# A change to a kernel

A Trainium2 kernel in raw Bass. Each change is traced through the code before it is run; then its result is given, and at the end why.

## The inputs

From the reference program:

~~~python
kernel_name = 'mk_flamingo_gated_d2_seqx_r4_414dc5'
~~~

The reference program's inputs, by name, type and shape:

~~~text
x: float32 [8, 112, 256]
ctx_768: float32 [8, 375, 192]
g_xattn: float32 [2]
g_ffn: float32 [2]
L0_xattn_Wq: float32 [256, 256]
L0_xattn_bq: float32 [256]
L0_xattn_Wk: float32 [192, 256]
L0_xattn_bk: float32 [256]
L0_xattn_Wv: float32 [192, 256]
L0_xattn_bv: float32 [256]
L0_xattn_Wo: float32 [256, 256]
L0_xattn_bo: float32 [256]
L0_ffn_ln_gamma: float32 [256]
L0_ffn_ln_beta: float32 [256]
L0_ffn_abel_w: float32 [256, 256]
L0_ffn_abel_b: float32 [256]
L0_ffn_moe_gate_w: float32 [256, 8]
L0_ffn_moe_gate_b: float32 [8]
L0_ffn_ew1: float32 [8, 256, 512]
L0_ffn_eb1: float32 [8, 512]
L0_ffn_ew2: float32 [8, 512, 256]
L0_ffn_eb2: float32 [8, 256]
L0_ffn_gens: float32 [3, 256, 256]
L0_ffn_gc_w: float32 [512, 1]
L0_ffn_gc_b: float32 [1]
L1_xattn_Wq: float32 [256, 1024]
L1_xattn_Wk: float32 [192, 1024]
L1_xattn_Wv: float32 [192, 1024]
L1_xattn_Wo: float32 [1024, 256]
L1_xattn_bo: float32 [256]
L1_xattn_q_down: float32 [256, 32]
L1_xattn_q_up: float32 [32, 1024]
L1_xattn_q_alpha: float32 [1]
L1_xattn_k_down: float32 [192, 32]
L1_xattn_k_up: float32 [32, 1024]
L1_xattn_k_alpha: float32 [1]
L1_xattn_v_down: float32 [192, 32]
L1_xattn_v_up: float32 [32, 1024]
L1_xattn_v_alpha: float32 [1]
L1_xattn_o_down: float32 [1024, 32]
L1_xattn_o_up: float32 [32, 256]
L1_xattn_o_alpha: float32 [1]
L1_xattn_Wk_ipa: float32 [192, 1024]
L1_xattn_Wv_ipa: float32 [192, 1024]
L1_ffn_Wg_s: float32 [512, 256]
L1_ffn_Wu_s: float32 [512, 256]
L1_ffn_Wd_s: float32 [256, 512]
L1_ffn_Wg: float32 [8, 512, 256]
L1_ffn_Wu: float32 [8, 512, 256]
L1_ffn_Wd: float32 [8, 256, 512]
L1_ffn_Wr: float32 [8, 256]
L1_ffn_rb: float32 [8]
~~~

## The kernel

This version passes the check below. Parts that the changes do not touch are left out, as marked.

~~~python
from contextlib import ExitStack
import concourse.bass as bass
from concourse import mybir
F32 = mybir.dt.float32
F16 = mybir.dt.float16
U32 = mybir.dt.uint32
ALU = mybir.AluOpType
ACT = mybir.ActivationFunctionType
AX = mybir.AxisListType
B, S, C = 8, 112, 256
KV, CKV = 375, 192
H = 16
# ... lines 13 to 20 left out
WS = 64.0
CLAMP = 10000.0
EPS = 1e-5
IPA = 4
# ... lines 25 to 27 left out
OS = 16.0
NP = H // 2
SQ, DEG = 2, 8
# ... lines 31 to 47 left out
PIECE = 512
# ... lines 49 to 100 left out
def build(nc, a, out):
    ctx = ExitStack()
    with ctx:
        def sb(name, shape, dt=F32):
            return ctx.enter_context(nc.sbuf_tensor(name, shape, dt))
        def sem(name):
            return ctx.enter_context(nc.semaphore(name))
        X = sb("X", [S, B, C])
        Y = sb("Y", [S, B, C])
# ... lines 110 to 128 left out
        SC = flat[0:S, 4100:4100 + 4 * KV].rearrange("p (a j n) -> p a j n", a=2, j=2)
# ... lines 130 to 167 left out
        SB_, TB_, OBK, GB = pb[0:2], pb[2:4], pb[4:6], pb[6:8]
# ... lines 169 to 191 left out
        BLK = E * PIECE
# ... lines 193 to 204 left out
        ST1, at = ST[:, 1, :], 0
# ... lines 206 to 230 left out
        earlier = rs(112, E * E).rearrange("p (e f) -> p e f", e=E)
# ... lines 232 to 263 left out
        def bc(ap, shape):
            return ap.broadcast_to(shape)
        names = """x_in small_in ident_set ones_col const_set ones_set below_set eyes_set
            tanh_done lora_scale
            merge_mm merge_added merge_hi merge_lo w1_in chunk_hi chunk_lo
# ... lines 269 to 278 left out
        for n in """s_mm0 qz_done0 mx_done0 clip_done0 exp_done0 t_mm0 hi_done0 pv_mm0 g_mm0 g_hi0 g_free0 r_done0 o_rd0
                s_mm1 mx_done1 exp_done1 t_mm1 hi_done1 lo_done1 pv_mm1 g_mm1 g_hi1 g_free1 r_done1 o_rd1
# ... lines 281 to 317 left out
        LORA_CHUNKS = len(lora_parts)
        chunks1 = []
        for j, (c0, w, dst) in enumerate(lora_parts):
            rows = slice(2 * RANK, 3 * RANK) if j < 2 else slice(RANK, 2 * RANK)
            chunks1.append((3 * RANK, w, a["lora"][:, c0:c0 + w], dst, [(rows, 0, w, dst[rows, :])], []))
        def context_cut(dst, j):
            hi = dst[:, 0, j * 2048:(j + 1) * 2048]
            return hi, [(slice(0, 128), 0, 1024, dst[:, 1, j * 2048:j * 2048 + 1024]),
                        (slice(K2, 128), 1024, 1024, hi[K2:128, 1024:2048])]
# ... lines 327 to 329 left out
        F0 = len(chunks0)
        def staged(n, c0, w):
            if F0 <= n < F0 + LORA_CHUNKS:
                home = (merge_at[0], merge_at[1], ZF[:, 1024:2048])[(n - F0) % 3]
                return home[0:chunks[n][0], c0:c0 + w]
            if n < F0:
# ... lines 336 to 338 left out
            o = (n - F0 - LORA_CHUNKS + 1) * 2048
            return flat[0:chunks[n][0], o + c0:o + c0 + w]
        def chunks_sync(sp, first, last):
            for n in range(first, last):
                if n >= F0 + STAGES:
                    sp.wait_ge(s["chunk_lo"], n - STAGES + 1)
                elif n >= F0:
                    sp.wait_ge(s["chunk_lo"], F0)
                sp.dma_start(staged(n, 0, chunks[n][1]), chunks[n][2]).then_inc(landing(n)[0], 16)
        def landing(n):
            if n >= F0:
                return s["chunk_in"][(n - F0) % STAGES], 16 * (4, 4, 8)[(n - F0) % STAGES] + 16 * ((n - F0) // STAGES + 1)
# ... lines 351 to 360 left out
        def merge_homes(h):
            c = slice(h * 1024, (h + 1) * 1024)
            hi, lo = merge_cut[h % 2]
            homes = [(hi, w1_dram[:, 0, c])]
# ... lines 365 to 368 left out
        def merge_product(pe, p):
            if p == 0:
                pe.wait_ge(s["chunk_lo"], F0 + LORA_CHUNKS)
            else:
                pe.wait_ge(s["merge_added"], p)
            for at, dn, up in factor_pairs(p):
                mm = pe.matmul(pb[5][:, at:at + up.shape[1]], dn, up, start=True, stop=True)
# ... lines 376 to 386 left out
        def merge_hi(act, h):
# ... lines 388 to 390 left out
            act.activation(merge_cut[h % 2][0], merge_at[h % 2], ACT.Copy, scale=WS).then_inc(s["merge_hi"], 1)
        def merge_lo(dve, h):
            dve.wait_ge(s["merge_hi"], h + 1)
            hi, lo = merge_cut[h % 2]
            rows = slice(0, 128)
            if h in (3, 5):
                rows, lo = slice(K2, 128), hi
            dve.scalar_tensor_tensor(lo[rows], merge_at[h % 2][rows], WS, hi[rows], ALU.mult, ALU.subtract)\
# ... lines 399 to 419 left out
        PRODUCTS = [[p for p in range(16) if product_step(p) == i] for i in range(NT + 4)]
        HIGHS = [[h for h in range(8) if product_step(2 * h + 1) + 1 == i] for i in range(NT + 4)]
        LOWS = [[h for h in range(8) if product_step(2 * h + 1) + 2 == i] for i in range(NT + 4)]
        def cut_hi(act, n):
            rows, cols, src, hi, lo, lora = chunks[n]
            chunk_arrived(act, n)
            act.activation(hi, staged(n, 0, cols), ACT.Copy,
                           scale=WS if n not in plain else 1.0).then_inc(s["chunk_hi"], 1)
        def lo_pieces(n):
            rows, cols, src, hi, lo, lora = chunks[n]
            return lo if isinstance(lo, list) else [(slice(0, rows), 0, cols, lo)]
        def cut_lo(dve, n, j):
            part, c0, w, dst = lo_pieces(n)[j]
            if j == 0:
                dve.wait_ge(s["chunk_hi"], n + 1)
            x = dve.scalar_tensor_tensor(dst, staged(n, c0, w)[part], WS if n not in plain else 1.0,
                                         chunks[n][3][part, c0:c0 + w], ALU.mult, ALU.subtract)
            if j == len(lo_pieces(n)) - 1:
                x.then_inc(s["chunk_lo"], 1)
        def chunks_vector(dve, first, last):
            for n in range(first, last):
                for j in range(len(lo_pieces(n))):
                    cut_lo(dve, n, j)
        def chunks_scalar(act, first, last):
            for n in range(first, last):
                cut_hi(act, n)
        plain = {n for n in range(F0) if chunks[n][1] == 4 * KV}
# ... lines 447 to 453 stand in the diff
                dve.wait_ge(nn_, B * use)
            for b in range(B):
                dve.bn_stats(stats[:, b, :], src[:, b, :]).then_inc(st_, 1)
            dve.wait_ge(st_, B * (use + 1))
            for b in range(B):
# ... lines 459 to 464 stand in the diff
                                  ALU.subtract, ALU.mult).then_inc(nn_, 1)
        def reciprocal_root(dve, small, root, sets, batches):
            sm_ = s["ln_small"]
            of = [lnc[:, i, 0:sets, batches] for i in range(LN_SMALL)]
            dve.wait_ge(s["ln_sqrt"], root)
            dve.reciprocal(of[2], of[1]).then_inc(sm_, 1)
            dve.wait_ge(sm_, small + 1)
            dve.tensor_tensor(of[3], of[2], of[2], ALU.mult).then_inc(sm_, 1)
            dve.wait_ge(sm_, small + 2)
            dve.tensor_tensor(of[4], of[3], of[0], ALU.mult).then_inc(sm_, 1)
            dve.wait_ge(sm_, small + 3)
            dve.tensor_scalar(of[5], of[4], -0.5, 1.5, ALU.mult, ALU.add).then_inc(sm_, 1)
            dve.wait_ge(sm_, small + 4)
            dve.tensor_tensor(of[6], of[5], of[2], ALU.mult).then_inc(sm_, 1)
            dve.wait_ge(sm_, small + 5)
        def norm_scalar(act, r):
            use = FREE_NORM[r]
            act.wait_ge(s["ln_small"], SMALL0[use] + 1)
            act.activation(lnc[:, 1, 0, :], lnc[:, 0, 0, :], ACT.Sqrt).then_inc(s["ln_sqrt"], 1)
        EDGE_PARTS = (slice(0, B - 1), slice(B - 1, B))
        def edge_sets(l):
            return 1 if l else 2
        def edge_small(l, part):
            return SMALL0[EDGE_NORM[l]] + part * (edge_sets(l) + 5)
        def edge_stats(dve, l, b):
            use = EDGE_NORM[l]
            if b == 0:
                dve.wait_ge(s["ln_norm"], B * use)
            dve.bn_stats(stats[:, b, :], X[:, b, :]).then_inc(s["ln_stats"], 1)
# ... lines 494 to 509 left out
        def edge_centre(dve, first, last):
            for b in range(first, last):
                dve.scalar_tensor_tensor(Z[:, b, :], X[:, b, :], mv[:, b, 0:1], gam[:, 0, :], ALU.subtract, ALU.mult)\
# ... lines 513 to 518 left out
        def edge_once(dve, first, last, done):
            for b in range(first, last):
                dve.tensor_scalar(Y[:, b, :], X[:, b, :], mv[:, b, 0:1], lnc[:, 6, 0, b:b + 1], ALU.subtract, ALU.mult)\
# ... lines 522 to 530 left out
        def edge_turn_tensor(pe, l, n):
# ... lines 532 to 536 left out
            for j, (k, b) in enumerate((k, b) for k in ks for b in range(b0, b0 + w)):
                mm = pe.transpose(pb[n % 4][:, j * S:(j + 1) * S], (Y if l else Z)[:, b, k * 128:(k + 1) * 128],
                                  identf[0:S, 0:S])
            mm.then_inc(s["ln_tmm"], 1)
        def edge_turn_scalar(act, l, n):
            i, src, hi, _ = edge_turn_at(l, n)
            act.wait_ge(s["ln_tmm"], i + 1)
            act.activation(hi, src, ACT.Copy).then_inc(s["ln_thi"], 1)
        def edge_turn_vector(dve, l, n):
            i, src, hi, lo = edge_turn_at(l, n)
            dve.wait_ge(s["ln_thi"], i + 1)
            dve.scalar_tensor_tensor(lo, src, 1.0, hi, ALU.mult, ALU.subtract).then_inc(s["ln_tlo"], 1)
# ... lines 549 to 551 left out
        def turn_tensor(pe, r, src, ready):
            for n, (k, g) in enumerate(GROUPS):
# ... lines 554 to 558 left out
                for j in range(4):
                    mm = pe.transpose(turn_bank(r, i)[:, j * S:(j + 1) * S], src[:, 4 * g + j, k * 128:(k + 1) * 128],
# ... lines 561 to 564 left out
        def turn_scalar(act, r):
            for n, (k, g) in enumerate(GROUPS):
                i = TURN0[r] + n
                act.wait_ge(s["ln_tmm"], i + 1)
                act.activation(xT[:, 0, k, g * HT:(g + 1) * HT], turn_bank(r, i)[:, 0:HT], ACT.Copy)\
                   .then_inc(s["ln_thi"], 1)
        def turn_vector(dve, r):
            for n, (k, g) in enumerate(GROUPS):
                i = TURN0[r] + n
                dve.wait_ge(s["ln_thi"], i + 1)
                dve.scalar_tensor_tensor(xT[:, 1, k, g * HT:(g + 1) * HT], turn_bank(r, i)[:, 0:HT], 1.0,
                                         xT[:, 0, k, g * HT:(g + 1) * HT], ALU.mult, ALU.subtract)\
# ... lines 577 to 618 left out
        def front_done(L, bv, bs, which):
            F, U, _, _ = counts(L)
# ... lines 621 to 642 left out
        def attention_tensor(pe, L):
# ... lines 644 to 651 left out
            def unit(kind, u, n, ns, bv, bs, behind=1):
# ... lines 653 to 679 left out
                elif u[0] == "i":
                    pe.wait_ge(g_free, front_done(L, bv, bs, "q"))
                    for h in range(H):
                        dst = bank[0:S, h * 2 * IPA:(h + 1) * 2 * IPA].rearrange("p (q j) -> p q j", q=2)
                        for qa in range(2):
                            mm = pe.matmul(dst, qz[:, bs % 2, qa, h, :], KI[:, :, h // 2, bass.ds(bv * IPA, IPA)],
# ... lines 686 to 781 left out
            if l == 0:
                pe.wait_ge(s["chunk_lo"], NC0)
# ... lines 784 to 800 left out
        QSCALE = {0: -0.25 / WS, 1: 0.125 / WS}
# ... lines 802 to 806 left out
        def attention_scalar(act, L):
            l = L.index
            g_mm, g_hi = s[f"g_mm{l}"], s[f"g_hi{l}"]
            def unit(kind, u, n, ns, bv, bs):
# ... lines 811 to 814 left out
                if u[0] == "q" and l == 0:
                    act.activation(qu[:, bs % 2, 0, :, :], bank[:, 0:2 * S].rearrange("p (t n) -> p t n", t=2),
                                   ACT.Copy, scale=QSCALE[0]).then_inc(g_hi, 1)
                elif u[0] == "q":
                    for side, (r, dst) in enumerate(q_cuts(L, u, bs)):
                        x = act.activation(dst(0), bank[r, 0:4 * S].rearrange("p (t n) -> p t n", t=4),
                                           ACT.Copy, scale=QSCALE[1])
                        if side:
                            x.then_inc(g_hi, 1)
                elif u[0] == "k":
                    act.activation(kT[bs % 2][0][:, u[1], 0:L.keys], bank[:, 0:L.keys], ACT.Copy,
                                   scale=1.0 / WS).then_inc(g_hi, 1)
                elif u[0] == "v":
                    m = min(CHUNK, L.keys - u[1] * CHUNK)
                    act.activation(V[0:m, bs % 2, 0, u[1], u[2] * 512:u[2] * 512 + L.vw], bank[0:m, 0:L.vw],
                                   ACT.Copy, scale=1.0 / WS).then_inc(g_hi, 1)
                else:
                    g = u[1]
                    act.activation(OT[:, 0, g * L.qt:(g + 1) * L.qt, :],
                                   bank[:, 0:L.qt * S].rearrange("p (t n) -> p t n", t=L.qt), ACT.Copy,
                                   scale=OS if l else 1.0)\
                       .then_inc(g_hi, 1)
            def exps(bv, bs, p, j):
# ... lines 838 to 844 left out
                src = SC[:, st % 2, j, :] if l == 0 else SB_[j][0:S, 0:L.keys]
                c = 2 * (st % 2) + j
                if l == 0:
                    act.activation(P_[:, st % 2, j, :], src, ACT.Exp, bias=nm[:, c:c + 1], scale=-1.0)\
                        .then_inc(s["exp_done0"], 1)
                    return
                act.activation(P_[:, st % 2, j, 0:L.keys], src, ACT.Exp, bias=nm[:, c:c + 1], scale=1.0,
                               accum_out=sums[:, bs % 2, h:h + 1]).then_inc(s["exp_done1"], 1)
            def hi(i, st):
# ... lines 854 to 856 left out
                act.activation(PT[:, st % 2, :, 0, :] if l else PT0[:, st % 2, :, :], TP2[0:CHUNK, :, 0:NCH * S], ACT.Copy)\
# ... lines 858 to 861 left out
            def batch(where, bv, bs):
                todo = unit_numbers(L, where, bv, bs)
                for p in range(NP):
                    if bs or p >= 1:
                        hi(bv * NP + p - 1, bs * NP + p - 1)
# ... lines 867 to 887 left out
            hi(B * NP - 1, B * NP - 1)
# ... lines 889 to 898 left out
        def attention_vector(dve, L):
            l = L.index
            g_mm, g_hi, g_free = s[f"g_mm{l}"], s[f"g_hi{l}"], s[f"g_free{l}"]
            step = ALU.mult, ALU.subtract
            F, U, _, _ = counts(L)
            EARLIER, ALL = 2 * F + (B - 2) * U, 2 * F + (B - 2) * U + 2 * len(L.out)
            TAIL = ALL - len(L.out)
            def unit(kind, u, n, ns, nh, bv, bs):
# ... lines 907 to 915 left out
                elif u[0] == "q":
                    for r, dst in q_cuts(L, u, bs):
                        x = dve.scalar_tensor_tensor(dst(1), bank[r, 0:4 * S].rearrange("p (t n) -> p t n", t=4),
                                                     QSCALE[1], dst(0), *step)
                elif u[0] == "k":
                    x = dve.scalar_tensor_tensor(kT[bs % 2][1][:, u[1], 0:L.keys], bank[:, 0:L.keys], 1.0 / WS,
                                                 kT[bs % 2][0][:, u[1], 0:L.keys], *step)
                elif u[0] == "v":
                    m = min(CHUNK, L.keys - u[1] * CHUNK)
                    c = slice(u[2] * 512, u[2] * 512 + L.vw)
                    x = dve.scalar_tensor_tensor(V[0:m, bs % 2, 1, u[1], c], bank[0:m, 0:L.vw], 1.0 / WS,
                                                 V[0:m, bs % 2, 0, u[1], c], *step)
                elif u[0] == "w":
                    x = dve.tensor_scalar(V0[0:CHUNK, bs % 2, u[1], :, 0:16],
                                          bank[0:CHUNK, 0:C].rearrange("p (h d) -> p h d", h=H), 1.0 / WS, None,
# ... lines 931 to 937 left out
                elif u[0] == "o":
                    xb = X[:, bass.ds(bv, 1), :]
                    x = dve.scalar_tensor_tensor(xb, bank[0:S, 0:C].rearrange("p (a n) -> p a n", a=1),
                                                 tgs[:, l:l + 1], xb, ALU.mult, ALU.add)
                else:
# ... lines 943 to 945 left out
                    dve.tensor_reduce(sc, bank[0:S, 0:H * 2 * IPA].rearrange("p (h q j) -> p h j q", h=H, q=2),
                                      AX.X, ALU.add).then_inc(s["ipa_sc1"], 1)
                    dve.wait_ge(s["ipa_sc1"], bv + 1)
                    dve.tensor_reduce(si[:, 0, :], sc, AX.X, ALU.max).then_inc(s["ipa_m1"], 1)
                    dve.wait_ge(s["ipa_m1"], bv + 1)
                    dve.tensor_tensor(zi[:, 0, :, :], sc, bc(si[:, 0, :].unsqueeze(2), [S, H, IPA]),
                                      ALU.subtract).then_inc(s["ipa_z1"], 1)
# ... lines 953 to 955 left out
            def ipa_rest(bv, bs):
                dve.wait_ge(s["ipa_e1"], bv + 1)
                dve.tensor_reduce(si[:, 1, :], zi[:, 1, :, :], AX.X, ALU.add).then_inc(s["ipa_s1"], 1)
# ... lines 959 to 965 left out
            def maxima(bv, bs, p):
# ... lines 967 to 979 left out
                dve.tensor_reduce(nm[:, c:c + 2], SP2[0:S, :, 0:L.keys], AX.X, ALU.max, negate=True)\
# ... lines 981 to 987 left out
            def normalise(bv, bs, g):
# ... lines 989 to 1003 left out
                dve.tensor_reduce(ob, halves, AX.X, ALU.add).then_inc(s[f"halves{l}"], 1)
# ... lines 1005 to 1039 left out
            if l == 0:
                dve.wait_ge(s["chunk_in"][2], 16 * 8)
                dve.tensor_scalar(lora_s[:, :], lora_s[:, :], 1.0 / (RANK * WS * WS), None, ALU.mult)\
# ... lines 1043 to 1079 left out
        def piece_gpsimd(pool, n, part):
            whole, hi, lo = cut_in[:, n % 2, :], cut_out[:, n % 2, 0, :], cut_out[:, n % 2, 1, :]
            if part == 0:
                pool.wait_ge(s["piece_in"][n % 2], 16 * (n // 2 + 1))
                pool.tensor_scalar(whole, whole, WS, None, ALU.mult).then_inc(s["cut_up"], 1)
            elif part == 1:
# ... lines 1086 to 1088 left out
                pool.tensor_copy(hi, whole).then_inc(s["cut_hi"], 1)
            else:
                pool.wait_ge(s["cut_hi"], n + 1)
                pool.tensor_tensor(lo, whole, hi, ALU.subtract).then_inc(s["cut_lo"], 1)
# ... lines 1093 to 1120 left out
        def weights0_sync(sp, homes, e):
            for home, q, c, n in homes:
                dst = home[:, 0:n * BLK].rearrange("p (c m) -> p c m", c=n)[:, :, e * PIECE:(e + 1) * PIECE]
                sp.dma_start(dst, cut0_dram[e, :, q, c:c + n, :]).then_inc(s["routed_in"][0], 16)
# ... lines 1125 to 1167 left out
        def attention_sync(sp, L):
# ... lines 1169 to 1178 left out
            for b in range(B):
# ... lines 1180 to 1182 left out
                if b == B - 1:
                    sp.wait_ge(s["g_free1"], G_ALL[1] - 2 * len(L.out))
# ... lines 1185 to 1203 left out
        def own_cut_scalar(act, j):
            n = F0 + LORA_CHUNKS + j
            whole = staged(n, 0, chunks[n][1])
            chunk_arrived(act, n)
            act.activation(whole, whole, ACT.Copy, scale=WS).then_inc(s["rt_act_0"], 1)
            act.wait_ge(s["rt_act_0"], 2 + j)
            act.activation(chunks[n][3], whole, ACT.Copy).then_inc(s["chunk_hi"], 1)
        def own_cut_gpsimd(pool, j):
            n = F0 + LORA_CHUNKS + j
            pool.wait_ge(s["chunk_hi"], n + 1)
            for i, (part, c0, w, dst) in enumerate(lo_pieces(n)):
                if i or j:
                    pool.wait_ge(s["chunk_lo"], F0 + LORA_CHUNKS + 2 * j + i)
                pool.tensor_tensor(dst, staged(n, c0, w)[part], chunks[n][3][part, c0:c0 + w], ALU.subtract)\
                    .then_inc(s["chunk_lo"], 1)
        L1 = layers[1]
        FIRST_V, FIRST_K = len(L1.v_units), len(L1.v_units) + len(L1.k_units)
        ahead_units = L1.v_units + L1.k_units
        ahead_stage = flat[:, 0:1024].rearrange("p (a n) -> p a n", a=2)
        def ahead_bank(n):
            return pb[3 + n % 3]
        def ahead_home(n, q):
            u = ahead_units[n]
            if u[0] == "k":
                return kT[0][q][:, u[1], 0:L1.keys]
            m = min(CHUNK, L1.keys - u[1] * CHUNK)
            return V[0:m, 0, q, u[1], u[2] * 512:u[2] * 512 + L1.vw]
        def ahead_tensor(pe, n):
            u = ahead_units[n]
            if n == 0:
                pe.wait_ge(s["routed_in"][0], 16 * len(HOMES0) * E + 32)
                pe.wait_ge(s["below_set"], 2)
# ... lines 1236 to 1242 stand in the diff
                    mm = pe.matmul(ahead_bank(n)[:, 0:L1.keys], w, c, start=(i == 0), stop=(i == 4))
            else:
                m = min(CHUNK, L1.keys - u[1] * CHUNK)
                pairs = context_products(W1, 2, slice(u[2] * L1.vw, (u[2] + 1) * L1.vw),
                                         lambda q, k: cT[:, q, k, u[1] * CHUNK:u[1] * CHUNK + m])
                for i, (w, c) in enumerate(pairs):
                    mm = pe.matmul(ahead_bank(n)[0:m, 0:L1.vw], c, w, start=(i == 0), stop=(i == 4))
            mm.then_inc(s["g_mm1"], 1)
        def ahead_scalar(act, n):
# ... lines 1252 to 1269 stand in the diff
                pairs = context_products(WI1, 0, slice(t * 128, (t + 1) * 128), lambda q, k: ci_sb[:, q, k, :])
                for i, (w, c) in enumerate(pairs):
                    mm = pe.matmul(IB[0][:, t * B * IPA:(t + 1) * B * IPA], w, c, start=(i == 0), stop=(i == 4))
            mm.then_inc(s["ipa_mm"], 1)
            for w in range(2):
                pairs = context_products(WI1, 1, slice(w * 512, (w + 1) * 512), lambda q, k: ci_sb[:, q, k, :])
                for i, (weight, c) in enumerate(pairs):
                    mm = pe.matmul(IB[1 + w][0:B * IPA, :], c, weight, start=(i == 0), stop=(i == 4))
                mm.then_inc(s["ipa_mm"], 1)
        def ipa_scalar(act):
            act.wait_ge(s["ipa_mm"], 1)
            act.activation(KI[:, 0, :, :].rearrange("p t n -> p (t n)"), IB[0][:, 0:8 * B * IPA], ACT.Copy,
                           scale=1.0 / WS).then_inc(s["ipa_hi"], 1)
            for w in range(2):
                act.wait_ge(s["ipa_mm"], 2 + w)
                act.activation(vi_sb[:, w * 512:(w + 1) * 512], IB[1 + w][0:B * IPA, :], ACT.Copy, scale=1.0 / WS)\
                   .then_inc(s["ipa_hi"], 1)
        def ipa_vector(dve):
            dve.wait_ge(s["ipa_hi"], 1)
            dve.scalar_tensor_tensor(KI[:, 1, :, :].rearrange("p t n -> p (t n)"), IB[0][:, 0:8 * B * IPA], 1.0 / WS,
                                     KI[:, 0, :, :].rearrange("p t n -> p (t n)"),
                                     ALU.mult, ALU.subtract).then_inc(s["ipa_lo"], 1)
            for w in range(2):
                dve.wait_ge(s["ipa_hi"], 2 + w)
                dve.scalar_tensor_tensor(vi_sb2[:, w * 512:(w + 1) * 512], IB[1 + w][0:B * IPA, :], 1.0 / WS,
                                         vi_sb[:, w * 512:(w + 1) * 512], ALU.mult, ALU.subtract)\
                   .then_inc(s["ipa_lo"], 1)
# ... lines 1297 to 1311 left out
        def logits_vector(dve, l, part, done):
            b0, b1 = ((0, B - 1), (B - 1, B))[part]
            dve.wait_ge(s[f"rt_mm_{l}"], part + 1)
            dve.scalar_tensor_tensor(lg[:, b0:b1, :],
                                     router_bank(b0)[0:S, b0 * E:b1 * E].rearrange("p (b e) -> p b e", b=b1 - b0),
                                     1.0 / WS, bc(router_bias[:, l:l + 1, :], [S, b1 - b0, E]), ALU.mult, ALU.add)\
# ... lines 1318 to 1343 left out
        def abel_scalar(act):
            for b in range(B):
                act.wait_ge(s["f_mm_0"], b + 1)
                act.activation(AB[:, b, :], GB[b % 2][0:S, 0:C], ACT.Gelu, scale=1.0 / WS).then_inc(s["f_act_0"], 1)
# ... lines 1348 to 1386 left out
        def route_vector(dve, l):
# ... lines 1388 to 1390 left out
            else:
                dve.tensor_scalar(tgs[:, 3:4], tg[:, 3:4], 1.0 / (WS * HS), None, ALU.mult)\
# ... lines 1393 to 1407 left out
            if l == 0:
                dve.tensor_tensor(w12[:, 2, :], m8[:, :, 0], m8[:, :, 1], ALU.subtract).then_inc(sm, 1)
# ... lines 1410 to 1425 left out
            dve.tensor_reduce(used, several[:, :, 0:7], AX.X, ALU.add).then_inc(done, 1)
# ... lines 1427 to 1430 left out
            dve.tensor_reduce(base, several, AX.X, ALU.add).then_inc(done, 1)
# ... lines 1432 to 1439 left out
            dve.tensor_reduce(slot, where, AX.X, ALU.add).then_inc(done, 1)
        def owner_vector(dve, l):
# ... lines 1442 to 1447 left out
            dve.tensor_reduce(owner, at_most, AX.X, ALU.add).then_inc(done, 1)
# ... lines 1449 to 1476 left out
        def table_vector(dve, l, first, last):
# ... lines 1478 to 1482 left out
            for step in range(first, last):
# ... lines 1484 to 1489 left out
                elif step == 1:
                    dve.wait_ge(tab, d + 1)
                    x = dve.tensor_tensor(in_tile, at_least[:, :, 0:NT], at_least[:, :, 1:NT + 1], ALU.subtract)
                elif step == 2:
                    x = dve.tensor_reduce(tile_no[:, :], at_least[:, :, 1:NT + 1], AX.X, ALU.add)
                elif step == 3:
                    x = dve.tensor_copy(weight_hi[:, :], weights)
                elif step == 4:
                    dve.wait_ge(tab, d + 4)
                    x = dve.tensor_tensor(weight_rest[:, :], weights, weight_hi[:, :], ALU.subtract)
# ... lines 1500 to 1521 left out
        def table_end_vector(dve, l):
# ... lines 1523 to 1537 left out
            dve.tensor_scalar(slot_weight[:, :], TAB[:, 2 * NT:3 * NT], 1.0 / (WS * HS * WLOW), None, ALU.mult)\
               .then_inc(done, 1)
            dve.wait_ge(done, d + 7)
            dve.scalar_tensor_tensor(slot_weight[:, :], TAB[:, NT:2 * NT], 1.0 / (WS * HS), slot_weight[:, :],
# ... lines 1542 to 1578 left out
        def tiles0_tensor(pe):
# ... lines 1580 to 1605 left out
            def down(i):
# ... lines 1607 to 1609 left out
                dst = YB[i % 2][:, 0:C]
                for q in range(2):
                    if i == 0 and q == 0:
                        pe.wait_ge(s["sel_set"], 4)
                    pe.matmul(dst, bc(sel16[:, i:i + 1], [E, SLOTS]), eb2[:, q, :], start=(q == 0), stop=False)
                n = 0
                for k in range(NM):
                    for qa, qb in PARTS:
                        w = block0_of[qb, 2 + k // 2][:, bass.ds(owner_of[i] * PIECE + k % 2 * C, C)]
                        mm = pe.matmul(dst, hTs0[:, i % 2, qa, k, :], w, start=False, stop=(n == 3 * NM - 1))
# ... lines 1620 to 1635 left out
        def cut_x0_scalar(act, i):
# ... lines 1637 to 1639 left out
            act.activation(xsT0[:, i % 3, 0, :, :], XB[:, 0:C].rearrange("p (k n) -> p k n", k=2), ACT.Copy)\
               .then_inc(s["x_hi"], 1)
        def cut_x0_vector(dve, i):
            dve.wait_ge(s["x_hi"], i + 1)
            dve.scalar_tensor_tensor(xsT0[:, i % 3, 1, :, :], XB[:, 0:C].rearrange("p (k n) -> p k n", k=2), 1.0,
                                     xsT0[:, i % 3, 0, :, :], ALU.mult, ALU.subtract).then_inc(s["x_lo"], 1)
        def tiles0_scalar(act):
            def give(i):
# ... lines 1648 to 1652 left out
                act.activation(ys0[:, i % 2, :], YB[i % 2][:, 0:C], ACT.Copy, scale=slot_weight[:, i:i + 1])\
# ... lines 1654 to 1656 left out
            for i in range(NT + 1):
                if i + 1 < NT:
                    cut_x0_scalar(act, i + 1)
                if i < NT:
# ... lines 1661 to 1663 left out
                    for m in range(NM):
                        x = act.activation(hf0[:, i % 2, m * SLOTS:(m + 1) * SLOTS],
                                           pb[i % 2][:, m * SLOTS:(m + 1) * SLOTS], ACT.Gelu,
                                           bias=tile_bias[:, m * NT + i:m * NT + i + 1], scale=1.0 / WS)
# ... lines 1668 to 1671 left out
                if i < LORA_CHUNKS:
                    cut_hi(act, F0 + i)
                for h in HIGHS[i]:
                    merge_hi(act, h)
        def tiles0_vector(dve):
            cut_x0_vector(dve, 0)
            for i in range(NT + 1):
# ... lines 1679 to 1682 left out
                if i < NT:
# ... lines 1684 to 1686 left out
                    hi = hTs0[:, i % 2, 0, :, :].rearrange("p k n -> p (k n)")
                    dve.tensor_scalar(hi, hf0[:, i % 2, :], HS, None, ALU.mult).then_inc(s["h_hi"], 1)
                    dve.wait_ge(s["h_hi"], i + 1)
                    dve.scalar_tensor_tensor(hTs0[:, i % 2, 1, :, :].rearrange("p k n -> p (k n)"), hf0[:, i % 2, :],
                                             HS, hi, ALU.mult, ALU.subtract).then_inc(s["h_lo"], 1)
                expm_vector(dve, units_beside(i))
                if i < LORA_CHUNKS:
                    cut_lo(dve, F0 + i, 0)
# ... lines 1695 to 1698 left out
        def tiles0_sync(sp):
            sp.wait_ge(s["chunk_lo"], F0 + LORA_CHUNKS)
# ... lines 1701 to 1777 left out
        def tiles_scalar(act):
            def cut_h(t):
# ... lines 1780 to 1782 left out
                act.activation(hTs[:, t % 2, 0, :, 0:rows(t)],
                               HB2[:, :].rearrange("p (k n) -> p k n", k=NM)[:, :, 0:rows(t)], ACT.Copy)\
                   .then_inc(s["h_hi"], 1)
            def cut_x(i):
# ... lines 1787 to 1789 left out
                act.activation(xsT[:, i % 2, 0, :, :], XB[:, 0:C].rearrange("p (k n) -> p k n", k=2), ACT.Copy)\
                   .then_inc(s["x_hi"], 1)
            def give(t):
# ... lines 1793 to 1798 left out
                act.activation(ys[:, i % 2, :], YB[t % 2][:, 0:C], ACT.Copy, scale=slot_weight[:, i:i + 1])\
                   .then_inc(s["y_given"], 1)
            for t in range(STEPS + 2):
                if t < STEPS:
# ... lines 1803 to 1805 left out
                    act.activation(sgs[0:rows(t), t % 2, :], GATE[t % 2][0:rows(t), :], ACT.Silu, scale=1.0 / WS)\
# ... lines 1807 to 1813 left out
        def weigh_gate_vector(dve, t):
# ... lines 1815 to 1818 left out
            dve.scalar_tensor_tensor(hfs[0:rows(t), t % 2, :], UP[t % 2][0:rows(t), :], HS / WS,
                                     sgs[0:rows(t), t % 2, :], ALU.mult, ALU.mult).then_inc(s["h_f"], 1)
        def tiles_vector(dve):
            for t in range(STEPS + 2):
                if 1 <= t < STEPS:
                    weigh_gate_vector(dve, t)
                if 1 <= t <= STEPS:
                    u = t - 1
                    dve.wait_ge(s["h_hi"], NT + u + 1)
                    dve.scalar_tensor_tensor(hTs[:, u % 2, 1, :, 0:rows(u)],
                                             HB2[:, :].rearrange("p (k n) -> p k n", k=NM)[:, :, 0:rows(u)], 1.0,
                                             hTs[:, u % 2, 0, :, 0:rows(u)], ALU.mult, ALU.subtract)\
                       .then_inc(s["h_lo"], 1)
                for u in rows_ahead(t):
                    dve.wait_ge(s["x_hi"], NT + u + 1)
                    dve.scalar_tensor_tensor(xsT[:, u % 2, 1, :, :], XB[:, 0:C].rearrange("p (k n) -> p k n", k=2), 1.0,
                                             xsT[:, u % 2, 0, :, :], ALU.mult, ALU.subtract).then_inc(s["x_lo"], 1)
# ... lines 1836 to 1839 left out
                if u >= 0 and not routed(u):
                    dve.wait_ge(s["y_mm"], NT + u + 1)
                    xb = X[:, batch_of(u), :]
# ... lines 1843 to 1852 left out
        def combine_vector(dve, pair):
# ... lines 1854 to 1857 left out
            for n, part in enumerate((Y, second1)):
                if n:
                    dve.wait_ge(s["ffn"], FFN0 + 2 * pair + 1)
                dve.tensor_tensor(X[:, two, :], X[:, two, :], part[:, two, :], ALU.add).then_inc(s["ffn"], 1)
        def weights_sync(sp, homes, first=0, last=E):
            for home, q, c, n in homes:
                for e in range(first, last):
                    dst = home[:, 0:n * BLK].rearrange("p (c m) -> p c m", c=n)[:, :, e * PIECE:(e + 1) * PIECE]
                    sp.dma_start(dst, cut_dram[e + 1, :, q, c:c + n, :]).then_inc(s["routed_in"][1], 16)
        def tiles_sync(sp, loaded):
            sp.wait_ge(s["g_free1"], G_ALL[1] - 1)
# ... lines 1869 to 1872 left out
            sp.wait_ge(s["g_free1"], G_ALL[1])
# ... lines 1874 to 1876 left out
            for pair in range(4):
                for side, part in enumerate((Y, second1)):
# ... lines 1879 to 1882 left out
            for pair in range(4):
                sp.wait_ge(s["ffn"], FFN0 + 2 * pair + 2)
                two = slice(2 * pair, 2 * pair + 2)
                sp.dma_start(out[two].rearrange("b s c -> s b c"), X[:, two, :]).then_inc(s["x_in"], 16)
# ... lines 1887 to 1897 left out
        def unit_scale(n):
            kind, g, t = EU[n]
            return {"horner": 1.0 / (WS * max(t, 1)), "turn": 1.0}.get(kind, 1.0 / WS)
# ... lines 1901 to 1936 left out
        def expm_first_scalar(act):
            act.wait_ge(s["e_in"], 32)
            act.activation(BT[:, 0, :, :, :].rearrange("p g k n -> p g (k n)"), GT, ACT.Copy,
                           scale=WS / 2 ** SQ).then_inc(s["e_hi"], 1)
            for g in range(3):
                act.wait_ge(s["e_f"], 3 + g + 1)
                act.activation(R16[:, 0, g, :, :], RF[:, g, :, :], ACT.Copy).then_inc(s["e_hi"], 1)
        def expm_scalar(act, units):
            for n in units:
                kind, g, t = EU[n]
                act.wait_ge(s["e_mm"], n + 1)
                act.activation((RT if kind == "turn" else R16)[:, 0, 2 if kind == "pair" else g, :, :],
                               exp_bank(n)[:, :].rearrange("p (k n) -> p k n", k=2), ACT.Copy, scale=unit_scale(n))\
                   .then_inc(s["e_hi"], 1)
        def expm_first_vector(dve):
            dve.wait_ge(s["e_in"], 32)
            for g in range(3):
                dve.tensor_scalar(RF[:, g, :, :].rearrange("p k n -> p (k n)"), RF[:, g, :, :].rearrange("p k n -> p (k n)"),
                                  WS / 2 ** SQ / DEG, None, ALU.mult).then_inc(s["e_f"], 1)
            for g in range(3):
                dve.wait_ge(s["e_f"], g + 1)
                for k in range(2):
                    diag = RF[:, g, k, k * 128:(k + 1) * 128]
                    x = dve.scalar_tensor_tensor(diag, identf[:, :], WS, diag, ALU.mult, ALU.add)
                x.then_inc(s["e_f"], 1)
        def expm_parts_vector(dve):
            dve.wait_ge(s["e_hi"], 1)
            dve.scalar_tensor_tensor(BT[:, 1, :, :, :].rearrange("p g k n -> p g (k n)"), GT,
                                     WS / 2 ** SQ, BT[:, 0, :, :, :].rearrange("p g k n -> p g (k n)"),
                                     ALU.mult, ALU.subtract).then_inc(s["e_lo"], 1)
            for g in range(3):
                dve.wait_ge(s["e_hi"], 2 + g)
                dve.tensor_tensor(R16[:, 1, g, :, :], RF[:, g, :, :], R16[:, 0, g, :, :], ALU.subtract)\
                   .then_inc(s["e_lo"], 1)
        def eyes_vector(dve):
            for t in range(1, DEG):
                x = dve.tensor_scalar(eyes[:, t - 1, :], identf[:, :], WS * t, None, ALU.mult)
            x.then_inc(s["eyes_set"], 1)
        def expm_vector(dve, units):
            for n in units:
                kind, g, t = EU[n]
                src = exp_bank(n)[:, :].rearrange("p (k n) -> p k n", k=2)
                r = 2 if kind == "pair" else g
                dve.wait_ge(s["e_hi"], 4 + n + 1)
                if n in KEPT:
                    dve.wait_ge(s["e_lo"], 4 + n - 2)
                    dve.tensor_scalar(RF[:, g, :, :], src, unit_scale(n), None, ALU.mult).then_inc(s["e_f"], 1)
                part = (RT if kind == "turn" else R16)[:, :, r, :, :]
                dve.scalar_tensor_tensor(part[:, 1, :, :], src, unit_scale(n), part[:, 0, :, :], ALU.mult,
                                         ALU.subtract).then_inc(s["e_lo"], 1)
# ... lines 1987 to 1995 left out
        def mix_tensor(pe, turned):
            pe.wait_ge(s["ln_tlo"], turned)
            pe.wait_ge(s["e_lo"], 4 + len(EU))
            for b in range(B):
# ... lines 2000 to 2008 left out
                if 1 <= b <= FIRST_V:
                    ahead_tensor(pe, b - 1)
        def residual_vector(dve, b, part):
# ... lines 2012 to 2017 left out
                edge_once(dve, b, b + 1, s["ffn"])
                dve.tensor_tensor_reduce(junk[:, b % 2, :], AB[:, b, :], gam[:, 2, :], 1.0, 0.0, ALU.mult,
                                         ALU.add, zz[:, 0, b:b + 1]).then_inc(s["mix"], 1)
            else:
                dve.wait_ge(s["ffn"], b + 1)
                dve.tensor_tensor(Y[:, b, :], Y[:, b, :], AB[:, b, :], ALU.add).then_inc(s["mix"], 1)
                dve.wait_ge(s["mix"], at + 2)
                dve.scalar_tensor_tensor(X[:, b, :], Y[:, b, :], tg[:, 1:2], X[:, b, :], ALU.mult, ALU.add)\
                   .then_inc(s["mix"], 1)
        RESIDUAL = 1 + 3 * B
        def mix_scalar(act):
            act.wait_ge(s["mix"], RESIDUAL + B + 1)
            act.activation(zz[:, 1, :], zz[:, 0, :], ACT.Sigmoid, bias=gc_b[:, 0:1], scale=1.0)\
               .then_inc(s["f_act_0"], 1)
        def mix_vector(dve):
            done = RESIDUAL
            dve.wait_ge(s["mix"], done)
            def gate(b):
                dve.wait_ge(s["f_dve_0"], b + 1)
                if b >= 2:
                    dve.wait_ge(s["mix"], done + b - 2 + 1)
                dve.tensor_tensor_reduce(junk[:, b % 2, :], Z[:, b, :], gam[:, 3, :], 1.0, 0.0, ALU.mult,
                                         ALU.add, zz[:, 2, b:b + 1]).then_inc(s["mix"], 1)
            pieces_stored(dve, FIRST_LAYER)
            for b in range(B):
                dve.wait_ge(s["f_mm_0"], B + b + 1)
                dve.scalar_tensor_tensor(Z[:, b, :], GB[b % 2][0:S, 0:C], 1.0 / WS, AB[:, b, :], ALU.mult,
# ... lines 2045 to 2050 stand in the diff
            dve.wait_ge(s["f_act_0"], B + 1)
            dve.tensor_scalar(zz[:, 2, :], zz[:, 1, :], tg[:, 1:2], None, ALU.mult).then_inc(s["mix"], 1)
            dve.wait_ge(s["mix"], done + B + 2)
            for b in range(B):
                dve.scalar_tensor_tensor(X[:, b, :], Z[:, b, :], zz[:, 2, b:b + 1], X[:, b, :], ALU.mult,
                                         ALU.add).then_inc(s["ffn"], 1)
        FFN0 = B + B
        G_ALL = [2 * counts(L)[0] + (B - 2) * counts(L)[1] + 2 * len(L.out) for L in layers]
        block = ctx.enter_context(nc.Block())
        @block.sync
        def _(sp):
            sp.dma_start(X[:, :, :], a["x"].rearrange("b s c -> s b c")).then_inc(s["x_in"], 16)
            chunks_sync(sp, 0, 2)
            sp.dma_start(tg[:, :], a["gates"].partition_broadcast(S)).then_inc(s["small_in"], 16)
            chunks_sync(sp, 2, NE)
            sp.wait_ge(s["chunk_lo"], 1)
            chunks_sync(sp, NE, NE + 3)
            sp.wait_ge(s["chunk_lo"], 3)
            chunks_sync(sp, NE + 3, NC0)
            sp.wait_ge(s["chunk_lo"], NE)
            sp.dma_start(lora_s[:, :], a["alphas"].partition_broadcast(128)).then_inc(s["chunk_in"][2], 16)
            sp.dma_start(gam[:, :, :], a["vecs"].partition_broadcast(S)).then_inc(s["chunk_in"][2], 16)
            sp.dma_start(b1[:, :, :], a["eb1"]).then_inc(s["chunk_in"][2], 16)
            sp.dma_start(gc_b[:, :], a["gc_b"].partition_broadcast(S)).then_inc(s["chunk_in"][2], 16)
            for l, name in enumerate(("gate_b", "rb")):
                o = ROW[name][0]
                sp.dma_start(router_bias[:, l, :], a["rows"][0, o:o + E].partition_broadcast(S)).then_inc(s["chunk_in"][2], 16)
            sp.wait_ge(s["zero_set"], 1)
# ... lines 2079 to 2087 left out
            chunks_sync(sp, F0, F0 + LORA_CHUNKS)
# ... lines 2089 to 2098 left out
            chunks_sync(sp, F0 + LORA_CHUNKS, NC1)
# ... lines 2100 to 2107 left out
            tiles_sync(sp, loaded)
            sp.wait_ge(s["x_in"], 16 * 5)
        @block.gpsimd
        def _(pool):
            pool.memset(cT[K2:128, 1, 1, :], 1.0).then_inc(s["below_set"], 1)
            pool.wait_ge(s["below_set"], 1)
            pool.memset(zeros, 0.0).then_inc(s["zero_set"], 1)
            pool.memset(V0[:, :, :, :, 16], 1.0).then_inc(s["ones_col"], 1)
            pool.memset(identf[:, :], 0.0).then_inc(s["ident_set"], 1)
            pool.wait_ge(s["ident_set"], 1)
            pool.affine_select(out=identf[:, :], in_=identf[:, :], compare_op=ALU.not_equal, fill=1.0, base=0,
                               pattern=[[-1, 128]], channel_multiplier=1).then_inc(s["ident_set"], 1)
            pool.memset(mask[:, :], 1.0).then_inc(s["ident_set"], 1)
            pool.wait_ge(s["ident_set"], 3)
            pool.affine_select(out=mask[:, :], in_=mask[:, :], compare_op=ALU.is_ge, fill=0.0, base=0,
                               pattern=[[-16, 8]], channel_multiplier=1).then_inc(s["ident_set"], 1)
            pool.wait_ge(s["ident_set"], 4)
            pool.affine_select(out=mask[:, :], in_=mask[:, :], compare_op=ALU.is_ge, fill=0.0, base=15,
                               pattern=[[16, 8]], channel_multiplier=-1).then_inc(s["ident_set"], 1)
            pool.iota(iota8[:, :], [[1, E]], base=0, channel_multiplier=0, allow_small_or_imprecise_dtypes=True)\
                .then_inc(s["ident_set"], 1)
            pool.wait_ge(s["ident_set"], 5)
            ranks_gpsimd(pool)
            attention_gpsimd(pool, layers[0])
            pool.wait_ge(s["g_free0"], G_ALL[0])
            pool.memset(cT[K2:128, 1, 1, :], 0.0).then_inc(s["below_set"], 1)
            pool.wait_ge(s["below_set"], 2)
            rows_gpsimd(pool, 0)
# ... lines 2136 to 2146 stand in the diff
            rows_gpsimd(pool, 1)
        @block.scalar
        def _(act):
            norm_scalar(act, 0)
            act.wait_ge(s["small_in"], 16)
            act.activation(tg[:, :], tg[:, :], ACT.Tanh).then_inc(s["tanh_done"], 1)
            cut_hi(act, 0)
            turn_scalar(act, 0)
            chunks_scalar(act, 1, NE)
            attention_scalar(act, layers[0])
            act.wait_ge(s["ln_norm"], B * 2)
            act.dma_start(rows_dram[0][0:T, :].rearrange("(b s) c -> s b c", b=B), Z[:, :, :]).then_inc(s["rows_out"], 16)
            expm_first_scalar(act)
            router_scalar(act, 0)
            act.wait_ge(s["e_lo"], 1)
            abel_scalar(act)
            for n in range(HEAD):
                expm_scalar(act, [n])
            tiles0_scalar(act)
            expm_scalar(act, range(TAIL_UNITS, len(EU)))
            turn_scalar(act, 2)
            for j in range(2):
                for n in range(3 * j, 3 * j + 3):
                    ahead_scalar(act, n)
                own_cut_scalar(act, j)
            mix_scalar(act)
            ipa_scalar(act)
            for n in range(FIRST_V, FIRST_K - 2):
                ahead_scalar(act, n)
            norm_scalar(act, 3)
            for n in range(FIRST_K - 2, FIRST_K):
# ... lines 2178 to 2182 left out
            act.dma_start(rows_dram[1][0:T, :].rearrange("(b s) c -> s b c", b=B), Y[:, :, :]).then_inc(s["rows_out"], 16)
# ... lines 2184 to 2186 left out
        def _(dve):
            dve.memset(ones16[:, :], 1.0).then_inc(s["ones_set"], 1)
            dve.memset(zero16[:, :], 0.0).then_inc(s["ones_set"], 1)
            dve.memset(os16[:, :], OS).then_inc(s["ones_set"], 1)
            dve.wait_ge(s["x_in"], 16)
            norm_vector(dve, 0, X, Y)
            cut_lo(dve, 0, 0)
            turn_vector(dve, 0)
            chunks_vector(dve, 1, NE)
            dve.wait_ge(s["tanh_done"], 1)
            dve.tensor_scalar(tgs[:, 0:1], tg[:, 0:1], 1.0 / WS, None, ALU.mult).then_inc(s["lora_scale"], 1)
            dve.tensor_scalar(tgs[:, 1:2], tg[:, 2:3], 1.0 / (WS * OS), None, ALU.mult).then_inc(s["lora_scale"], 1)
            dve.wait_ge(s["lora_scale"], 2)
            attention_vector(dve, layers[0])
            earlier_vector(dve)
            expm_first_vector(dve)
            route_vector(dve, 0)
            table_vector(dve, 0, 0, TABLE)
            eyes_vector(dve)
            table_end_vector(dve, 0)
            owner_vector(dve, 0)
            bias_vector(dve)
            expm_vector(dve, range(HEAD))
            tiles0_vector(dve)
            for h in [h for i in range(NT + 1, NT + 4) for h in LOWS[i]]:
                merge_lo(dve, h)
            expm_vector(dve, range(TAIL_UNITS, len(EU)))
# ... lines 2214 to 2221 stand in the diff
            attention_vector(dve, layers[1])
            route_vector(dve, 1)
            tiles_vector(dve)
        @block.tensor
        def _(pe):
            pe.wait_ge(s["ident_set"], 2)
            turn_tensor(pe, 0, Y, halves_of(0))
            pe.wait_ge(s["ln_tlo"], 4)
            pe.wait_ge(s["chunk_lo"], NE)
            pe.wait_ge(s["ones_set"], 3)
            pe.wait_ge(s["below_set"], 1)
            pe.wait_ge(s["ones_col"], 1)
            attention_tensor(pe, layers[0])
            router_tensor(pe, 0, 0)
            edge_turn_tensor(pe, 0, 4)
            for part in range(1, 3):
                router_tensor(pe, 0, part)
            abel_tensor(pe)
            bias_tensor(pe)
            expm_tensor(pe, range(HEAD))
            tiles0_tensor(pe)
            pe.wait_ge(s["y_rd"], NT)
            expm_tensor(pe, range(TAIL_UNITS, len(EU)))
            turn_tensor(pe, 2, back0, [(s["back_sum"], g + 1) for g in range(2)])
            mix_tensor(pe, TURN0[3])
            pe.wait_ge(s["chunk_lo"], NC1 + 2)
            pe.wait_ge(s["ipa_ctx"], 4)
            ipa_tensor(pe)
            for n in range(FIRST_V, FIRST_K):
                ahead_tensor(pe, n)
            turn_tensor(pe, 3, Y, halves_of(3))
# ... lines 2253 to 2262 left out
def _layout(inputs, np):
    i = {k: np.asarray(v) for k, v in inputs.items()}
    f = np.float32
    def tiles(w, rows):
        n = w.shape[0] // rows
# ... lines 2268 to 2312 left out
def kernel(**inputs):
# ... lines 2314 to 2318 left out
    args = {n: nc.dram_tensor(f"in_{n}", v.shape, F32, kind="ExternalInput").ap() for n, v in arrays.items()}
# ... lines 2320 to 2323 left out
~~~

## The check

Each version is built for the chip and then run in the instruction-level simulator with its race detector on. The run must end, and the outputs must be finite and agree with the reference within bounds. A version can fail by a data race, a semaphore race, a deadlock, NaN or inf, wrong values, a read of memory that it has not written, or a refusal by the build. The simulator fills memory that was never written with NaN and refuses most reads of bytes that still belong to an earlier tile. The race detector takes semaphore waits and drains, with what follows from them, as order. Queue order serves between TensorE's matmuls and transposes, except in the row-tile case below; on another engine it does not order a compute instruction's write after an earlier compute instruction's read, whatever the distance. It also counts as data races, when nothing orders them, two engines on one PSUM bank and 32-partition quadrant, reads included; two matmuls from different row tiles of one tiling mode into one bank and quadrant; and two Pool instructions in which different Q7 cores both read or both write the same 16 partitions, the cores being counted from each operand's start partition. A wait on an engine's compute instruction covers its earlier compute instructions. Most reads of SBUF or PSUM bytes last written under another tensor's name are refused, padding included.

## Change 1, to the kernel above

~~~diff
--- before.py
+++ after.py
@@ -447,7 +447,7 @@
         NC0, NC1 = len(chunks0), len(chunks)
         FREE_NORM, EDGE_NORM = {0: 0, 3: 2}, (1, 3)
         SMALL0, SQRT0, TURN0 = (0, 6, 20, 26), (0, 1, 3, 4), (0, 4, 9, 13, 17)
-        def norm_vector(dve, r, src, dst):
+        def norm_vector(dve, r, src, dst, between=(0, 0)):
             st_, ag_, sm_, nn_ = s["ln_stats"], s["ln_aggr"], s["ln_small"], s["ln_norm"]
             use = FREE_NORM[r]
             if use:
@@ -459,6 +459,8 @@
                 dve.bn_aggr(mv[:, b, :], stats[:, b, :]).then_inc(ag_, 1)
             dve.wait_ge(ag_, B * (use + 1))
             dve.tensor_scalar(lnc[:, 0, 0, :], mv[:, :, 1], EPS, None, ALU.add).then_inc(sm_, 1)
+            for n in range(*between):
+                ahead_vector(dve, n)
             reciprocal_root(dve, SMALL0[use] + 1, SQRT0[use] + 1, 1, slice(0, B))
             for b in range(B):
                 dve.tensor_scalar(dst[:, b, :], src[:, b, :], mv[:, b, 0:1], lnc[:, 6, 0, b:b + 1],
@@ -1236,7 +1238,7 @@
             if n == FIRST_V:
                 pe.wait_ge(s["e_in"], 32 + 32)
             if n >= 3:
-                pe.wait_ge(s["g_hi1"], n - 2)
+                pe.wait_ge(s["g_free1"], n - 2)
             if u[0] == "k":
                 pairs = context_products(W1, 1, slice(u[1] * 128, (u[1] + 1) * 128), lambda q, k: cT[:, q, k, 0:L1.keys])
                 for i, (w, c) in enumerate(pairs):
@@ -1252,18 +1254,12 @@
             hi = ahead_home(n, 0)
             src = ahead_bank(n)[0:hi.shape[0], 0:hi.shape[1]]
             act.wait_ge(s["g_mm1"], n + 1)
-            act.activation(hi, src, ACT.Copy, scale=1.0 / WS)
-            if n >= 2:
-                act.wait_ge(s["g_free1"], n - 1)
-            act.activation(ahead_stage[0:hi.shape[0], n % 2, 0:hi.shape[1]], src, ACT.Copy, scale=1.0 / WS)\
-               .then_inc(s["g_hi1"], 1)
-        def ahead_gpsimd(pool, n):
+            act.activation(hi, src, ACT.Copy, scale=1.0 / WS).then_inc(s["g_hi1"], 1)
+        def ahead_vector(dve, n):
             hi = ahead_home(n, 0)
-            pool.wait_ge(s["g_hi1"], n + 1)
-            if n in (FIRST_V // 2, FIRST_V):
-                pool.wait_ge(s["chunk_lo"], F0 + LORA_CHUNKS + 4 * n // FIRST_V)
-            pool.tensor_tensor(ahead_home(n, 1), ahead_stage[0:hi.shape[0], n % 2, 0:hi.shape[1]], hi, ALU.subtract)\
-                .then_inc(s["g_free1"], 1)
+            dve.wait_ge(s["g_hi1"], n + 1)
+            dve.scalar_tensor_tensor(ahead_home(n, 1), ahead_bank(n)[0:hi.shape[0], 0:hi.shape[1]], 1.0 / WS, hi,
+                                     ALU.mult, ALU.subtract).then_inc(s["g_free1"], 1)
         IB = pb[0:3]
         def ipa_tensor(pe):
             for t in range(8):
@@ -2045,6 +2041,8 @@
                                          ALU.subtract).then_inc(s["f_dve_0"], 1)
                 if b >= 1:
                     gate(b - 1)
+                if 2 <= b:
+                    ahead_vector(dve, b - 2)
             gate(B - 1)
             dve.wait_ge(s["mix"], done + B)
             dve.tensor_tensor(zz[:, 0, :], zz[:, 0, :], zz[:, 2, :], ALU.add).then_inc(s["mix"], 1)
@@ -2136,11 +2134,7 @@
             pool.wait_ge(s["e_lo"], 4 + len(EU))
             pool.memset(qflat[:, 0:3072], 0.0).then_inc(s["const_set"], 1)
             for j in range(2):
-                for n in range(3 * j, 3 * j + 3):
-                    ahead_gpsimd(pool, n)
                 own_cut_gpsimd(pool, j)
-            for n in range(FIRST_V, FIRST_K):
-                ahead_gpsimd(pool, n)
             pool.wait_ge(s["ffn"], FFN0)
             pool.memset(qflat[:, 3072:7168], 0.0).then_inc(s["const_set"], 1)
             attention_gpsimd(pool, layers[1])
@@ -2214,8 +2208,10 @@
             turn_vector(dve, 2)
             mix_vector(dve)
             dve.wait_ge(s["ffn"], FFN0)
-            norm_vector(dve, 3, X, Y)
+            norm_vector(dve, 3, X, Y, (FIRST_V, FIRST_V + 4))
             ipa_vector(dve)
+            for n in range(FIRST_V + 4, FIRST_K):
+                ahead_vector(dve, n)
             turn_vector(dve, 3)
             dve.wait_ge(s["const_set"], 2)
             dve.wait_ge(s["g_free1"], FIRST_K)
~~~

### Trace

1. The diff, hunk by hunk.
- Hunk 1: `norm_vector` gains `between=(0, 0)`.
- Hunk 2: `ahead_vector(dve, n)` runs between the `lnc[:, 0, 0, :]` write and `reciprocal_root`; touches `g_hi1`, `g_free1`, `pb[3 + n % 3]`, `kT[0]`.
- Hunk 3: `ahead_tensor` reuses its bank on `g_free1 >= n - 2`, not `g_hi1`.
- Hunk 4: `ahead_scalar` drops the `ahead_stage` copy and its `g_free1` wait; `ahead_gpsimd` becomes `ahead_vector`, reading PSUM, without the `chunk_lo` waits.
- Hunk 5: `mix_vector` runs units 0 to 5 for b = 2 to 7.
- Hunk 6: the Pool queue loses all ahead units and their waits.
- Hunk 7: VectorE runs units `FIRST_V` to `FIRST_V + 3` inside `norm_vector(dve, 3, ...)`, the rest after `ipa_vector`.

2. Counts. ScalarE runs units 0 to 5, then `range(FIRST_V, ...)`, so `FIRST_V` = 6. `ipa_tensor` loops over 8 key tiles of 128 columns, which suggests `FIRST_K` = 14; `k_units` is left out. With 14, VectorE runs 0..5, 6..9, 10..13, each once and in order, so `g_free1` = n + 1 after unit n, as with Pool. The later `dve.wait_ge(s["g_free1"], FIRST_K)` still meets 14.

3. Operands. `scalar_tensor_tensor` has one PSUM tensor input (`ahead_bank`), one SBUF input (`hi`), an immediate scalar and an SBUF output. The Trainium skill, "PSUM — Partial Sum Buffer", allows VectorE at most one tensor input from PSUM, which holds. All start at partition 0. `hi` is written by ScalarE under the same name before `g_hi1` reaches n + 1. The value is bank/WS minus `hi`; the old path staged bank/WS and subtracted `hi`. WS = 64 scales exactly, so the result matches.

4. Bank reuse inside the ring. Units 0, 1, 2 use `pb[3]`, `pb[4]`, `pb[5]`; unit 3 reuses `pb[3]` on `g_free1 >= 1`, VectorE's unit 0, which waited `g_hi1 >= 1`. Unit 13 uses `pb[4]` on `g_free1 >= 11`, unit 10. ScalarE and VectorE on one bank are serial through `g_hi1`. Both readers finish before TensorE rewrites.

5. Cycle in the mix phase? TensorE issues `ahead_tensor(pe, b - 1)` after its products for b. Unit 3 comes at b = 4 and needs `g_free1 >= 1`. VectorE gives that at its b = 2, after `f_mm_0 >= B + 3`, which TensorE issued earlier. Unit 5 (b = 6) needs VectorE unit 2, at its b = 4. VectorE unit 3 (b = 5) needs `g_hi1 >= 4`, which ScalarE gives only after `own_cut_scalar(act, 0)`; that waits on `chunk_arrived` (left out) and `rt_act_0`. The chunk's DMA waits on `chunk_lo` values F0 or `n - STAGES + 1`, produced before `mix_vector` or by Pool. TensorE's waits at lines 2000 to 2008 are left out. Among the printed lines no wait points back into `mix_vector`.

6. Cycle in the key phase? TensorE: `ipa_tensor`, then units 6..13. ScalarE: `ipa_scalar`, units 6..11, `norm_scalar(act, 3)`, units 12, 13. VectorE: `ln_small` increment, units 6..9, `reciprocal_root`, `ipa_vector`, units 10..13.
- ScalarE unit 11 needs TensorE unit 11, which needs `g_free1 >= 9`, VectorE unit 8. That lies inside `between`, before the `ln_sqrt` wait.
- ScalarE's Sqrt needs `ln_small >= 21`, incremented before `between`.
- TensorE unit 12 needs `g_free1 >= 10` (unit 9, in `between`); unit 13 needs unit 10, after `reciprocal_root`, which needs only the Sqrt after ScalarE unit 11.
- `ipa_tensor` needs `chunk_lo >= NC1 + 2` and `ipa_ctx >= 4`; Pool now reaches `own_cut_gpsimd` without ahead waits. The source of `ipa_ctx` is left out.

The four inserted units are enough to keep the chain open.

7. The removed `chunk_lo` waits. At n = 3 Pool waited for `F0 + LORA_CHUNKS + 2`, at n = 6 for `+ 4`. These are the increments of its own `own_cut_gpsimd` (two pieces each for j = 0, 1). Does a low half of `V` or `kT[0]` overlay the bytes those instructions read? They read `staged(n, ...)` = `flat[:, 2048:4096]` and `flat[:, 4096:6144]`, and the high halves `chunks[n][3]`.
- n = 6: VectorE follows `g_hi1 >= 7`, then `g_mm1 >= 7`, and TensorE passed `pe.wait_ge(s["chunk_lo"], NC1 + 2)` first. With two own cuts NC1 = F0 + LORA_CHUNKS + 2, so this is `+ 4`. The order survives.
- n = 3: VectorE now has only ScalarE's `own_cut_scalar(act, 0)` before it, not Pool's subtraction. ScalarE wrote `ahead_home(3, 0)` in the passing code after a `g_mm1` wait only, so the high half of `V` is clear of Pool's operands. Each old wait directly followed an own cut on the same queue, which fits separating two Pool instructions whose Q7 cores differ: the last piece of each cut starts at partition `K2`. The Trainium skill, "GPSIMD Engine Reference", states that consecutive Pool instructions are no barrier between cores. That need leaves with the move to VectorE. The allocation of `V` is left out, so an overlay of the low half is not excluded by print.

8. New Pool neighbours. `pool.memset(qflat[:, 0:3072], 0.0)` is now followed by `own_cut_gpsimd(pool, 0)` piece 0, which waits only `chunk_hi`. Both span partitions from 0 if `qflat` does, so the same cores serve the same partitions. Piece 1 and all j = 1 pieces wait on `chunk_lo` for the previous Pool instruction, which covers the memset too. After the last piece (start `K2`) comes `memset(qflat[:, 3072:7168])` behind `ffn >= FFN0`. Previously unit 6's `chunk_lo` wait separated them. Does `ffn >= 16` imply `chunk_lo >= + 4`? It follows `mix_vector`, hence `f_act_0 >= B + 1` from `mix_scalar`, which comes after `own_cut_scalar(act, 1)` but not after Pool's subtraction. No printed wait orders the `K2` piece before this memset. The piece writes partitions `K2`..127 with cores counted from `K2`; the memset writes from partition 0. Different cores write the same 16 partitions, the check's third kind of race, provided `K2` > 0, which the split rows `slice(K2, 128)` imply. Whether the detector also needs overlapping bytes is not stated; the old waits before writes to `V` and `kT` suggest that it does not.

9. Remaining places. The last readers of `pb[3..5]` are now VectorE units 11..13; `turn_tensor(pe, 3, ...)` waits at lines 554 to 558 and `turn_bank` are left out. `ahead_stage` is unused.

10. Weighing. Operands, values and wait cycles close. The open fault is step 8: the last `own_cut_gpsimd` piece and `pool.memset(qflat[:, 3072:7168], 0.0)` have lost their ordering, on every schedule. The bank handover of step 9 is possible and of the same kind. A data race is the forecast.

Verdict before the run: it fails with a data race (chance of passing: 27 in 100).

### Result

The version failed with a data race.

~~~text
RaceCondition: Serialization hazard (Pool instruction with Q7 core 0 writing SBUF partitions 64-79 then Pool instruction with Q7 core 4 writing SBUF partitions 64-79): the earlier instruction is Pool instruction #249 and engine Pool is only synchronized with Pool instructions through #248 when the current instruction issues; two Q7 cores both reading, or both writing, the same 16 SBUF partitions at the same time can corrupt data and hang the Pool engine (seen on trn2 hardware). Make the Pool engine wait for the earlier instruction's completion before it issues the current one.
Earlier instruction:
I-1209 :  PL TensorTensor wait:S[chunk_lo]>=19 out=[dt.float16@KT_set+789504:[[12288, 64], [1, 1024]]] in=[dt.float32@ST_set+398336:[[6144, 64], [1, 1024]], dt.float16@KT_set+789504:[[12288, 64], [1, 1024]]] op=AluOpType.subtract  update:S[chunk_lo]++1
Current instruction:
I-1211 :  PL Memset wait:S[ffn]>=16 out=[dt.float16@qz_set+3072:[[7168, 128], [1, 4096]]] mode=Const constant=0  update:S[const_set]++1
~~~

## Trying a fix

Step 8 found it. #249 is own_cut_gpsimd's last piece: it waits chunk_lo>=19, writes from K2 = 64, so core 0 serves 64-79. I-1211 is the qflat[:, 3072:7168] memset, where core 4 does. It needs chunk_lo>=20, NC1 + 2, beside its ffn wait.

~~~diff
--- before.py
+++ after.py
@@ -2137,4 +2137,5 @@
                 own_cut_gpsimd(pool, j)
             pool.wait_ge(s["ffn"], FFN0)
+            pool.wait_ge(s["chunk_lo"], NC1 + 2)
             pool.memset(qflat[:, 3072:7168], 0.0).then_inc(s["const_set"], 1)
             attention_gpsimd(pool, layers[1])
~~~

The last piece itself raises chunk_lo to 20, so the new wait covers it and cannot close a cycle; TensorE already waits for that count. The other Pool pieces keep their waits. Two risks remain: the memset no longer follows the ahead units, so a left-out reader of qflat may be exposed, and the handover of the banks of VectorE's last units rests on left-out lines. Passing is the likelier outcome. Chance of passing: 77 in 100.

The patched version passed the check.

The run confirms the missing wait: nothing else was changed, and the check passes, though the patched version was not run on a chip. It cures the fault, because the memset now waits for the piece's completion. It gives up only the overlap of those two Pool instructions and no part of the change. `NC1 + 2` = 20 rested on the left-out `chunks`; the pass bears it out.

## Why change 1 failed

Two Q7 cores may not both write the same 16 partitions at once. The message states the rule and says that breaking it can corrupt data and hang Pool, as seen on trn2 hardware (not run here). The Trainium skill, "GPSIMD Engine Reference", agrees that consecutive Pool instructions are no barrier. Before the change, the `chunk_lo` wait of `ahead_gpsimd` at `n = FIRST_V` stood between the pair.

The trace in hindsight. Step 8 decided it, and it holds. The message settles `K2` = 64, and its different tensors, `KT_set` and `qz_set`, show that overlapping bytes are likely not needed. The patched version keeps the whole change, so the simulator finds no race in step 7's possible overlay of `V` or step 9's handover of `pb[3..5]`, and no cycle in steps 5 and 6. Steps 2 (`FIRST_K` = 14), 5, 6, 7 (`NC1`) and 9 rested on left-out lines; step 8 assumed that `qflat` starts at partition 0, which the message bears out (128 partitions, offset 3072 within a row of 7168).

To carry over. When work is moved off the Pool queue, list the waits deleted with it and check each pair of Pool instructions, adjacent or not, that no wait separates any more: where operands that both read or both write some of the same partitions start at different partitions, the later one needs a wait that covers the earlier one's completion, even for different tensors.
